# A change to a kernel

A Trainium2 kernel in raw Bass. Each change is traced through the code before it is run; then its result is given, and at the end why.

## The inputs

From the reference program:

~~~python
kernel_name = 'mk_flamingo_gated_d1_seqx_r4_69a3da'
~~~

The reference program's inputs, by name, type and shape:

~~~text
x: float32 [8, 256, 1024]
ctx_4096: float32 [8, 256, 1024]
g_xattn: float32 [1]
g_ffn: float32 [1]
L0_xattn_Wt: float32 [256, 256]
L0_xattn_Wp: float32 [256, 256]
L0_xattn_Wg: float32 [256, 256]
L0_xattn_Wz: float32 [256, 32]
L0_xattn_gn_w: float32 [256]
L0_xattn_gn_b: float32 [256]
L0_ffn_A_w: float32 [512, 1024]
L0_ffn_B_w: float32 [1024, 512]
L0_ffn_Wq_w: float32 [16, 1024]
L0_ffn_keys: float32 [64, 16]
~~~

## The kernel

This version passes the check below. Parts that the changes do not touch are left out, as marked.

~~~python
# ... lines 1 to 6 stand in the diff
    ALU = mybir.AluOpType
    ACT = mybir.ActivationFunctionType
    NB, C, D = x.shape
    P = 128
    T = C // P
    HALF = 512
    NH = D // HALF
    GROUP = Wz.shape[1]
    GPT = P // GROUP
    NN = A_w.shape[0]
    NE, RD = keys.shape
    RANK = NN // NE
    KD = D // P
    KN = NN // P
    ZC = NN + NE
    ZH = ZC // 2
    E0 = ZH // RANK
    E1 = NE - E0
    EPS = 1e-5
    FFN_SCALE = 32 / 16
    TAKEN = -3.0e38
    USES = T * NH
# ... lines 29 to 41 left out
    with ExitStack() as stack:
        def sb(name, shape, dt=f32):
            return stack.enter_context(nc.sbuf_tensor(name, shape, dt))
        def sem(name):
            return stack.enter_context(nc.semaphore(name))
        def sems(name, n):
            return [sem(f"{name}{i}") for i in range(n)]
# ... lines 49 to 52 left out
        Wu_hi, Wu_lo = sb("Wu_hi", [P, T, C], f32r), sb("Wu_lo", [P, T, C], f32r)
        x_sb, c_sb = sb("x_sb", [P, T, D]), sb("c_sb", [P, T, D])
        c_hi, c_lo = sb("c_hi", [P, T, D], f32r), sb("c_lo", [P, T, D], f32r)
        q_hi, q_lo = sb("q_hi", [P, T, D], f32r), sb("q_lo", [P, T, D], f32r)
        ln_sb = sb("ln_sb", [P, T, D])
        uw_sb = sb("uw_sb", [P, T, D])
        xt_sb = sb("xt_sb", [P, T, D])
        res_sb = sb("res_sb", [P, T, D])
        o_sb = sb("o_sb", [P, T, D])
        g_sb = sb("g_sb", [P, 2, HALF])
        hT_hi, hT_lo = sb("hT_hi", [P, T, KD * P], f32r), sb("hT_lo", [P, T, KD * P], f32r)
        zg_sb = sb("zg_sb", [P, T, NN])
# ... lines 65 to 88 stand in the diff
        wt_nat = o_sb[:, 1, 0:half].rearrange("p (t c) -> p t c", t=T)
        wz_nat = o_sb[:, 1, half:half + T * P].rearrange("p (t m) -> p t m", t=T)
        wz_in_rows = o_sb[:, 1, half + T * P:half + T * P + T * GROUP].rearrange("p (t i) -> p t i", t=T)
        wq_nat = zg_sb[0:RD, :, :].rearrange("r t n -> r (t n)")
        keys_nat = g_sb[0:NE, 0, 0:RD]
        wzT = g_sb[:, 1, 0:T * P].rearrange("p (t o) -> p t o", t=T)
        keysT = g_sb[0:RD, 1, T * P:T * P + NE]
        lots = [stage[:, :], res_sb[:, 0, :], res_sb[:, 1, :]]
        N_LOTS = KN + KD // 2
        z_ps = [stack.enter_context(nc.psum_tensor(f"z_ps{i}", [P, HALF], f32)) for i in range(2)]
        t_ps = [stack.enter_context(nc.psum_tensor(f"t_ps{i}", [P, HALF], f32)) for i in range(2)]
        w_ps = [stack.enter_context(nc.psum_tensor(f"w_ps{i}", [P, HALF], f32)) for i in range(4)]
        x_in, c_in, c_in_first, gates_in = sem("x_in"), sem("c_in"), sem("c_in_first"), sem("gates_in")
        wz_in, wt_in = sem("wz_in"), sem("wt_in")
        wp_in, wg_in, keys_in, wq_in, gn_in = sem("wp_in"), sem("wg_in"), sem("keys_in"), sem("wq_in"), sem("gn_in")
        lot_in = sems("lot_in", N_LOTS)
        o_free = sems("o_free", T)
        pool_set, consts, wz_blocks, tanh_done, c_scaled, c_lo_first = (
            sem("pool_set"), sem("consts"), sem("wz_blocks"), sem("tanh_done"), sem("c_scaled"),
            sem("c_lo_first"))
        prep_done, prep_hi, prep_lo = sem("prep_done"), sem("prep_hi"), sem("prep_lo")
        x_var, x_rstd, xt_done, q_done, q_hi_s, q_lo_s = (
            sem("x_var"), sem("x_rstd"), sem("xt_done"), sems("q_done", T), sems("q_hi_s", T), sem("q_lo_s"))
        c_hi_s, c_lo_s = sems("c_hi_s", T), sem("c_lo_s")
        u_done, u_copied = sems("u_done", USES), sems("u_copied", USES)
        g_done, g_copied = sems("g_done", USES), sems("g_copied", USES)
# ... lines 115 to 121 stand in the diff
            sems("z_done", T), sems("max_done", T), sems("exp_done", T), sems("zg_done", T))
        zT_done, zT_hi_s, zT_lo_s = sems("zT_done", T), sems("zT_hi_s", T), sems("zT_lo_s", T)
        out_done, out_added = sems("out_done", USES), sems("out_added", USES)
        dve_step = sem("dve_step")
        stack.enter_context(nc.allow_non_contiguous_dma(reason="norm weights and gates: a few hundred bytes"))
        block = stack.enter_context(nc.Block())
        SMALL = ["wz", "keys", "wu", "router", "wg", "wp"]
# ... lines 129 to 139 left out
        def groups_after_pg(k, i):
            n = after_u[-1] + 2 * k + i
            return [n] if n < n_late else []
# ... lines 143 to 147 left out
        def prep_dest(n):
            kind, i, g = PREP[n]
            ps = prep_bank(n)
# ... lines 151 to 161 left out
            if kind == "router":
                cols = slice(NN, NN + NE)
# ... lines 164 to 171 left out
        def _(sp):
            sp.dma_start(wz_in_rows, Wz.rearrange("(t p) i -> p t i", p=P)).then_inc(wz_in, 16)
            sp.dma_start(wt_nat, Wt.rearrange("(t p) c -> p t c", p=P)).then_inc(wt_in, 16)
            sp.dma_start(c_sb[:, 0, :], sample(c_v, 0)[:, 0, :]).then_inc(c_in_first, 16)
            sp.dma_start(c_sb[:, 1:T, :], sample(c_v, 0)[:, 1:T, :]).then_inc(c_in, 16)
            sp.dma_start(wg_nat, Wg.rearrange("(t p) c -> p t c", p=P)).then_inc(wg_in, 16)
            sp.dma_start(wp_nat, Wp.rearrange("(t p) c -> p t c", p=P)).then_inc(wp_in, 16)
            sp.dma_start(x_sb[:, :, :], sample(x_v, 0)).then_inc(x_in, 16)
            def load_lot(j):
                place = lots[j % len(lots)]
                if j >= len(lots):
                    sp.wait_ge(prep_done, LOT_DONE[j - len(lots)])
                if j < KN:
                    sp.dma_start(place, a_v[j]).then_inc(lot_in[j], 16)
                else:
                    sp.dma_start(place.rearrange("p (t n) -> p t n", t=2), b_v[j - KN]).then_inc(lot_in[j], 16)
            for j in range(len(lots)):
                load_lot(j)
            sp.dma_start(gates[:, 0:1], g_xattn.partition_broadcast(P)).then_inc(gates_in, 16)
            sp.dma_start(gates[:, 1:2], g_ffn.partition_broadcast(P)).then_inc(gates_in, 16)
            sp.dma_start(gnw[:, :], gn_w.rearrange("(t p) -> p t", p=P)).then_inc(gn_in, 16)
            sp.dma_start(gnb[:, :], gn_b.rearrange("(t p) -> p t", p=P)).then_inc(gn_in, 16)
# ... lines 194 to 200 stand in the diff
            def store(b, n):
                for t in range(T):
                    sp.wait_ge(out_added[NH * t + NH - 1], n + 1)
                    sp.dma_start(tile_of(o_v, b, t), o_sb[:, t, :]).then_inc(o_free[t], 16)
            load(1, 1)
            with sp.Fori(0, NB - 2) as b:
                load(b + 2, sp.snap(b + 2))
                store(b, b + 1)
            store(NB - 2, NB - 1)
            for k in range(USES):
                t, h = divmod(k, NH)
                cols = slice(h * HALF, (h + 1) * HALF)
                sp.wait_ge(out_added[k], NB + 1)
                sp.dma_start(o_v[NB - 1, t][:, cols], o_sb[:, t, cols]).then_inc(o_free[t], 16)
            for t in range(T):
                sp.wait_ge(o_free[t], 16 * (NB + NH))
        @block.gpsimd
# ... lines 218 to 224 stand in the diff
                pool.wait_ge(c_hi_s[t], n)
                if t == 0:
                    pool.wait_ge(p_done[USES - 1], prev)
                return pool.tensor_tensor(c_lo[:, t, :], c_sb[:, t, :], c_hi[:, t, :].bitcast(f32), ALU.subtract)
            def x_root(n):
                pool.wait_ge(x_var, n)
                pool.tensor_tensor(x_rs[:, :], x_ve[:, :], minus_half[:, :], ALU.pow).then_inc(x_rstd, 1)
            def query_low(n):
                for t in range(T):
                    pool.wait_ge(q_hi_s[t], n)
                    last = pool.tensor_tensor(q_lo[:, t, :], ln_sb[:, t, :], q_hi[:, t, :].bitcast(f32),
                                              ALU.subtract)
                last.then_inc(q_lo_s, 1)
# ... lines 238 to 247 stand in the diff
            for k in range(USES):
                t, h = divmod(k, NH)
                at = (slice(None), t, slice(h * HALF, (h + 1) * HALF))
# ... lines 251 to 269 stand in the diff
            act.dma_start(wq_nat, Wq).then_inc(wq_in, 16)
            def prep(n):
                src, hi, lo = prep_dest(n)
                act.wait_ge(prep_done, n + 1)
                act.activation(hi, src, ACT.Copy).then_inc(prep_hi, 1)
            def ctx_hi(n, prev):
                if prev is None:
                    act.wait_ge(c_in_first, 16)
                else:
                    act.wait_ge(c_in, act_c_in)
                    act.wait_ge(p_done[USES - 1], prev)
                for t in range(T):
                    if prev is None and t > 0:
                        act.wait_ge(c_in, 16)
                    act.activation(c_hi[:, t, :], c_sb[:, t, :], ACT.Copy).then_inc(c_hi_s[t], 1)
            def query_hi(n):
                for t in range(T):
# ... lines 287 to 301 stand in the diff
                    act.wait_ge(p_reduced[k - 2], n)
                act.activation(g_sb[:, k % 2, :], w_ps[2 * (k % 2)][:, :], ACT.Copy).then_inc(g_copied[k], 1)
            def hT_high(t, n):
                for g in range(2):
                    k = 2 * t + g
                    act.wait_ge(hT_done[k], n)
                    act.activation(hT_hi[:, t, g * HALF:(g + 1) * HALF], t_ps[g][:, :], ACT.Copy)\
                       .then_inc(hT_hi_s[k], 1)
            def zT_high(t, n):
                act.wait_ge(zT_done[t], n)
                act.activation(zT_hi[:, t, :], t_ps[0][:, :], ACT.Copy).then_inc(zT_hi_s[t], 1)
            def exps(t, n):
                act.wait_ge(max_done[t], n)
                act.activation(ex[:, :], sc[:, :], ACT.Exp, bias=neg_max[:, 0:1]).then_inc(exp_done[t], 1)
            def scale_ctx(k):
                t, h = divmod(k, NH)
                at = (slice(None), t, slice(h * HALF, (h + 1) * HALF))
                if k == 0:
                    act.wait_ge(tanh_done, 1)
                act.activation(xt_sb[at], c_sb[at], ACT.Copy, scale=tg[:, 0:1]).then_inc(c_scaled, 1)
            for n in range(n_first - 1):
                prep(n)
# ... lines 324 to 332 stand in the diff
            act.activation(tg[:, :], gates[:, :], ACT.Tanh).then_inc(tanh_done, 1)
            for k in range(USES):
                g_copy(k, 1)
                for i in range(2):
                    for n in groups_after_pg(k, i):
# ... lines 338 to 366 stand in the diff
            exps(1, NB)
            zT_high(1, NB)
        @block.vector
        def _(dve):
            steps = [0]
            def step(instruction):
                instruction.then_inc(dve_step, 1)
                steps[0] += 1
            def settle():
                dve.wait_ge(dve_step, steps[0])
            def fresh_steps():
                settle()
                dve.sem_clear(dve_step)
                steps[0] = 0
            def prep(n):
                src, hi, lo = prep_dest(n)
                dve.wait_ge(prep_hi, n + 1)
                if lo is None:
                    dve.engine_nop().then_inc(prep_lo, 1)
                    return
                last = dve.tensor_tensor(lo, src, hi.bitcast(f32), ALU.subtract)
                if n < n_late:
                    last.then_inc(prep_lo, 1)
                else:
                    last.then_inc(out_added[n - n_late], 1)
            def x_stats(n, n_dma):
                dve.wait_ge(x_in, n_dma)
                for t in range(T):
                    for h in range(NH):
                        step(dve.bn_stats(x_st[:, t, 6 * h:6 * h + 6], x_sb[:, t, h * HALF:(h + 1) * HALF]))
                settle()
                for t in range(T):
                    step(dve.bn_aggr(x_mv[:, t, :], x_st[:, t, :]))
                settle()
                dve.tensor_scalar(x_ve[:, :], x_mv[:, :, 1], EPS, None, ALU.add).then_inc(x_var, 1)
            def x_plus_ctx(n, n_dma):
# ... lines 403 to 420 stand in the diff
                dve.tensor_scalar(neg_max[:, :], top_a[:, 0:1], -1.0, None, ALU.mult).then_inc(max_done[t], 1)
                step(dve.match_replace(sc1[:, :], top_a[:, :], sc[:, :], TAKEN))
                settle()
                step(dve.max(top_b[:, :], sc1[:, :]))
                settle()
                step(dve.match_replace(sc2[:, :], top_b[:, :], sc1[:, :], TAKEN))
                settle()
                dve.wait_ge(exp_done[t], n)
                step(dve.scalar_tensor_tensor(eg[:, :], sc2[:, :], TAKEN, ex[:, :], ALU.is_equal, ALU.mult,
                                              accum_out=g_sum[:, :]))
# ... lines 431 to 440 stand in the diff
                k = 2 * t + g
                at = (slice(None), t, slice(g * HALF, (g + 1) * HALF))
                dve.wait_ge(hT_hi_s[k], n)
                dve.tensor_tensor(hT_lo[at], t_ps[g][:, :], hT_hi[at].bitcast(f32), ALU.subtract)\
                   .then_inc(hT_lo_s[k], 1)
            def hT_low(t, n):
                for g in range(2):
                    hT_low_part(t, g, n)
            def zT_low(t, n):
# ... lines 450 to 466 stand in the diff
                dve.wait_ge(mean_read, n)
                step(dve.tensor_tensor(u_dev[:, :], u_mv[:, :, 0], g_mean[:, :], ALU.subtract))
                settle()
# ... lines 470 to 475 stand in the diff
                dve.wait_ge(g_copied[k], n)
                if h > 0:
                    dve.wait_ge(p_reduced[k - 1], n)
                dve.wait_ge(p_done[k], n)
                dve.tensor_tensor_reduce(out=g_sb[:, k % 2, :], in0=w_ps[2 * (k % 2) + 1][:, :],
                                         in1=g_sb[:, k % 2, :], scale=1.0,
                                         scalar=0.0 if h == 0 else att_half[:, t:t + 1],
                                         op0=ALU.mult, op1=ALU.add, accum_out=into).then_inc(p_reduced[k], 1)
            def slopes(n):
                dve.wait_ge(va_sum, n)
                dve.tensor_copy(va[:, :], t_ps[1][:, 0:2 * T]).then_inc(va_read, 1)
                dve.wait_ge(va_read, n)
                step(dve.scalar_tensor_tensor(a2[:, :], va[:, 0:T], float(GROUP * GROUP), va[:, 0:T],
                                              ALU.mult, ALU.mult))
                step(dve.scalar_tensor_tensor(att[:, :], va[:, 0:T], float(GROUP), gnw_t[:, :],
                                              ALU.mult, ALU.mult))
                settle()
                for t in range(T):
                    last = dve.tensor_scalar(y_ve[:, t:t + 1], a2[:, t:t + 1], va[:, T + t:T + t + 1], EPS,
                                             ALU.mult, ALU.add)
                last.then_inc(y_var, 1)
# ... lines 497 to 535 stand in the diff
                cols = slice(h * HALF, (h + 1) * HALF)
                if h == 0:
                    dve.wait_ge(o_free[t], n_dma)
                if k == 0:
                    dve.wait_ge(res_done, n)
                dve.wait_ge(out_done[k], n)
                dve.scalar_tensor_tensor(o_sb[:, t, cols], w_ps[k][:, :], tg2[:, 0:1], res_sb[:, t, cols],
                                         ALU.mult, ALU.add).then_inc(out_added[k], 1)
# ... lines 544 to 550 left out
            for g in range(GPT):
                rows = slice(g * GROUP, g * GROUP + GROUP)
                last = dve.tensor_copy(wz_nat[rows, :, rows], wz_in_rows[rows, :, :])
            last.then_inc(wz_blocks, 1)
            for n in range(n_first - 1):
                prep(n)
            for t in range(T):
                dve.wait_ge(c_hi_s[t], 1)
                dve.tensor_tensor(c_lo[:, t, :], c_sb[:, t, :], c_hi[:, t, :].bitcast(f32), ALU.subtract)\
                   .then_inc(c_lo_first if t == 0 else c_lo_s, 1)
            prep(n_first - 1)
            x_stats(1, 16)
            for k in range(USES):
                for n in groups_after_u(k):
# ... lines 565 to 576 stand in the diff
            step(dve.tensor_scalar(gnb_t[:, :], gnb[:, :], tg[:, 0:1], None, ALU.mult))
            step(dve.tensor_scalar(tg2[:, :], tg[:, 1:2], FFN_SCALE, None, ALU.mult))
            for k in range(USES):
                if k > 0:
                    for n in groups_after_pg(k, 0):
                        prep(n)
                reduce_pg(k, 1)
                if k == MEANS_AT[0]:
                    group_deviation(1)
# ... lines 586 to 592 stand in the diff
            finish_attention(1, late_groups)
# ... lines 594 to 604 stand in the diff
                for k in range(USES):
                    reduce_pg(k, m)
                    if k == 1:
                        zT_low(1, n)
                finish_attention(m, lambda k: add_out(k, n, n_dma))
# ... lines 610 to 616 stand in the diff
            for k in range(USES):
                add_out(k, NB, 16 * NB)
                if k == 0:
                    zT_low(1, NB)
        @block.tensor
        def _(pe):
            def prep(n):
                kind, i, g = PREP[n]
                ps = prep_bank(n)
                if n >= n_late:
                    k = n - n_late
                    pe.wait_ge(g_copied[USES - 2 + k // 2] if k % 2 == 0 else p_reduced[USES - 2 + k // 2], 1)
                elif n >= 2:
                    pe.wait_ge(prep_lo, n - 1)
                if kind in ("wp", "wg"):
                    nat, arrived = (wp_nat, wp_in) if kind == "wp" else (wg_nat, wg_in)
                    pe.wait_ge(arrived, 16)
                    for o in range(T):
                        for c in range(T):
                            last = pe.transpose(ps[:, c * C + o * P:c * C + o * P + P],
                                                nat[:, o, c * P:c * P + P], ident[:, :])
                elif kind == "wz":
                    pe.wait_ge(wz_blocks, 1)
                    for o in range(T):
                        last = pe.transpose(ps[:, o * P:o * P + P], wz_nat[:, o, :], ident[:, :])
                elif kind == "wu":
                    pe.wait_ge(wt_in, 16)
                    pe.wait_ge(prep_hi, SMALL.index("wz") + 1)
                    for o in range(T):
                        for c in range(T):
                            last = pe.matmul(ps[:, c * C + o * P:c * C + o * P + P],
                                             wt_nat[:, o, c * P:c * P + P], wzT[:, o, :], start=True, stop=True)
                elif kind == "keys":
                    pe.wait_ge(keys_in, 16)
                    last = pe.transpose(ps[0:RD, 0:NE], keys_nat, ident[0:NE, 0:NE])
                elif kind == "router":
                    pe.wait_ge(wq_in, 16)
                    pe.wait_ge(prep_hi, SMALL.index("keys") + 1)
                    for k in range(KD):
                        last = pe.matmul(ps[:, k * NE:k * NE + NE], wq_nat[:, k * P:k * P + P], keysT,
                                         start=True, stop=True)
                elif kind == "a":
                    pe.wait_ge(lot_in[i], 16)
                    for k in range(4):
                        d = (4 * g + k) * P
                        last = pe.transpose(ps[:, k * P:k * P + P], lots[i % len(lots)][:, d:d + P], ident[:, :])
                else:
                    j = KN + i // 2
                    pe.wait_ge(lot_in[j], 16)
                    for k in range(KN):
# ... lines 667 to 686 stand in the diff
                    first = 2 * (k % 2)
                    pe.wait_ge(u_copied[first] if k < 2 else g_copied[k - 2], n)
                    product(w_ps[first][:, :], Wg_hi, Wg_lo, c_hi, c_lo, k, g_done[k])
                    between(k, 0)
                    if k == 0:
                        pe.wait_ge(q_lo_s, n)
                    pe.wait_ge(u_copied[first + 1] if k < 2 else p_reduced[k - 2], n)
                    product(w_ps[first + 1][:, :], Wp_hi, Wp_lo, q_hi, q_lo, k, p_done[k])
                    between(k, 1)
            def group_means(n):
                pe.wait_ge(u_stats, n)
                pe.matmul(t_ps[1][:, 0:T], group_mean[:, :], u_mv[:, :, 0], start=True, stop=True)\
                  .then_inc(mean_sum, 1)
            def group_att_var(n):
                pe.wait_ge(mean_read, n)
                pe.wait_ge(p_reduced[USES - 1], n)
                pe.matmul(t_ps[1][:, 0:2 * T], group_mean[:, :], att_var[:, :], start=True, stop=True)\
# ... lines 704 to 716 stand in the diff
                        pe.wait_ge(hT_lo_s[2 * t + k // 4], n)
                    row = slice(k * P, k * P + P)
                    for h, w in ((hT_hi, A_hi), (hT_hi, A_lo), (hT_lo, A_hi)):
                        for i in range(2):
                            last = pe.matmul(banks[i][:, 0:ZH], h[:, t, row], w[:, k, i * ZH:(i + 1) * ZH],
                                             start=(k == 0 and h is hT_hi and w is A_hi),
                                             stop=(k == KD - 1 and h is hT_lo))
                    if k == 3 and middle:
                        middle()
                last.then_inc(z_done[t], 1)
            def zT(t, n):
                pe.wait_ge(zg_done[t], n)
                for k in range(KN):
                    last = pe.transpose(t_ps[0][:, k * P:k * P + P], zg_sb[:, t, k * P:k * P + P], ident[:, :])
                last.then_inc(zT_done[t], 1)
            def out_product(k, n, middle=None):
                t, h = divmod(k, NH)
                cols = slice(h * HALF, (h + 1) * HALF)
                pe.wait_ge(zT_lo_s[t], n)
                for j in range(KN):
                    row = slice(j * P, j * P + P)
                    for z, w in ((zT_hi, B_hi), (zT_hi, B_lo), (zT_lo, B_hi)):
                        last = pe.matmul(w_ps[k][:, :], z[:, t, row], w[:, j, cols],
                                         start=(j == 0 and z is zT_hi and w is B_hi),
                                         stop=(j == KN - 1 and z is zT_lo))
                    if j == KN // 2 - 1 and middle:
                        middle()
                last.then_inc(out_done[k], 1)
# ... lines 745 to 753 left out
            def prep_after_pg(k, i):
                if (k, i) == MEANS_AT:
                    pe.wait_ge(prep_lo, groups_after_pg(2, 0)[-1] + 1)
# ... lines 757 to 759 left out
                for n in groups_after_pg(k, i):
                    prep(n)
            pg_products(1, prep_after_pg)
            pe.wait_ge(prep_lo, n_late)
# ... lines 764 to 775 stand in the diff
                pe.wait_ge(zg_done[0], n)
                z_product(1, n)
                pe.wait_ge(hT_lo_s[3], n)
                group_means(m)
                def between(k, i):
                    if (k, i) == (2, 0):
                        pe.wait_ge(zT_lo_s[0], n)
                        zT(1, n)
                pg_products(m, between)
                pe.wait_ge(g_copied[2], m)
                out_product(0, n, lambda: group_att_var(m))
# ... lines 787 to 808 stand in the diff
                pe.wait_ge(hT_lo_s[2], NB)
                zT(0, NB)
            z_product(1, NB, first_gated, banks=w_ps[NH:USES])
            for k in range(NH):
                pe.wait_ge(out_added[k], NB)
                out_product(k, NB, (lambda: zT(1, NB)) if k == 1 else None)
            for k in range(NH, USES):
# ... lines 816 to 833 left out
~~~

## The check

Each version is built for the chip and then run in the instruction-level simulator with its race detector on. The run must end, and the outputs must be finite and agree with the reference within bounds. A version can fail by a data race, a semaphore race, a deadlock, NaN or inf, wrong values, a read of memory that it has not written, or a refusal by the build. The simulator fills memory that was never written with NaN and refuses most reads of bytes that still belong to an earlier tile.

## Change 1, to the kernel above

~~~diff
--- before.py
+++ after.py
@@ -1,6 +1,7 @@
 import concourse.bass as bass
 from concourse import mybir
 from contextlib import ExitStack
+import math
 def flamingo_block(nc, x, ctx, g_xattn, g_ffn, Wt, Wp, Wg, Wz, gn_w, gn_b, A_w, B_w, Wq, keys, out):
     f32 = mybir.dt.float32
     f32r = mybir.dt.float32r
@@ -65,24 +66,25 @@
         zT_hi, zT_lo = sb("zT_hi", [P, T, KN * P], f32r), sb("zT_lo", [P, T, KN * P], f32r)
         stage = sb("stage", [P, D])
         ident, group_mean = sb("ident", [P, P]), sb("group_mean", [P, P])
-        minus_half = sb("minus_half", [P, T])
+        minus_half, minus_mean, eps = sb("minus_half", [P, T]), sb("minus_mean", [P, T]), sb("eps", [P, T])
         gates, tg, tg2 = sb("gates", [P, 2]), sb("tg", [P, 2]), sb("tg2", [P, 1])
         gnw, gnb = sb("gnw", [P, T]), sb("gnb", [P, T])
         gnw_t, gnb_t = sb("gnw_t", [P, T]), sb("gnb_t", [P, T])
         x_st, x_mv = sb("x_st", [P, T, NH * 6]), sb("x_mv", [P, T, 2])
         x_ve, x_rs = sb("x_ve", [P, T]), sb("x_rs", [P, T])
         u_st, u_mv = sb("u_st", [P, T, NH * 6]), sb("u_mv", [P, T, 2])
-        w_st, w_mv = sb("w_st", [P, T, NH * 6]), sb("w_mv", [P, T, 2])
+        xt_sum, neg_xt, neg_u = sb("xt_sum", [P, T]), sb("neg_xt", [P, T]), sb("neg_u", [P, T])
+        w_sq, kappa0 = sb("w_sq", [P, T]), sb("kappa0", [P, T])
         w_ve, w_rs = sb("w_ve", [P, T]), sb("w_rs", [P, T])
         g_mean, u_dev = sb("g_mean", [P, T]), sb("u_dev", [P, T])
         att_half, att_var = sb("att_half", [P, T]), sb("att_var", [P, 2 * T])
         va, att, a2 = sb("va", [P, 2 * T]), sb("att", [P, T]), sb("a2", [P, T])
         y_ve, y_rs = sb("y_ve", [P, T]), sb("y_rs", [P, T])
-        slope, shift = sb("slope", [P, T]), sb("shift", [P, T])
+        slope, kappa = sb("slope", [P, T]), sb("kappa", [P, T])
         sc, sc1, sc2 = sb("sc", [P, NE]), sb("sc1", [P, NE]), sb("sc2", [P, NE])
         top_a, top_b, neg_max = sb("top_a", [P, 8]), sb("top_b", [P, 8]), sb("neg_max", [P, 1])
         ex, eg = sb("ex", [P, NE]), sb("eg", [P, NE])
-        g_sum, g_rec = sb("g_sum", [P, 1]), sb("g_rec", [P, 1])
+        g_sum, g_rec, g_scale = sb("g_sum", [P, 1]), sb("g_rec", [P, 1]), sb("g_scale", [P, 1])
         half = T * C
         wp_nat = o_sb[:, 0, 0:half].rearrange("p (t c) -> p t c", t=T)
         wg_nat = o_sb[:, 0, half:2 * half].rearrange("p (t c) -> p t c", t=T)
@@ -115,7 +117,9 @@
         p_done, p_reduced = sems("p_done", USES), sems("p_reduced", USES)
         u_stats, mean_sum, mean_read = sem("u_stats"), sem("mean_sum"), sem("mean_read")
         va_sum, va_read, y_var, y_rstd = sem("va_sum"), sem("va_read"), sem("y_var"), sem("y_rstd")
-        w_var, w_rstd, h_done = sems("w_var", T), sems("w_rstd", T), sems("h_done", 2 * T)
+        xt_summed, xt_mid, u_mean, pool_step = sem("xt_summed"), sem("xt_mid"), sems("u_mean", T), sem("pool_step")
+        w_done, w_squared, w_rstd = sems("w_done", T), sem("w_squared"), sem("w_rstd")
+        kappa_done = sem("kappa_done")
         hT_done, hT_hi_s, hT_lo_s = sems("hT_done", 2 * T), sems("hT_hi_s", 2 * T), sems("hT_lo_s", 2 * T)
         res_done = sem("res_done")
         z_done, max_done, exp_done, zg_done = (
@@ -194,7 +198,8 @@
             for j in range(len(lots), N_LOTS):
                 load_lot(j)
             def load(b, n_prev):
-                sp.wait_ge(xt_done, n_prev)
+                sp.wait_ge(xt_summed, n_prev)
+                sp.wait_ge(q_done[T - 1], n_prev)
                 sp.wait_ge(c_lo_s, n_prev)
                 sp.dma_start(x_sb[:, :, :], sample(x_v, b)).then_inc(x_in, 16)
                 sp.dma_start(c_sb[:, :, :], sample(c_v, b)).then_inc(c_in, 16)
@@ -218,7 +223,9 @@
         def _(pool):
             pool.memset(ident[:, :], 0.0).then_inc(pool_set, 1)
             pool.memset(minus_half[:, :], -0.5).then_inc(pool_set, 1)
-            pool.wait_ge(pool_set, 2)
+            pool.memset(minus_mean[:, :], -1.0 / D).then_inc(pool_set, 1)
+            pool.memset(eps[:, :], EPS).then_inc(pool_set, 1)
+            pool.wait_ge(pool_set, 4)
             pool.affine_select(out=ident[:, :], in_=ident[:, :], compare_op=ALU.not_equal, fill=1.0,
                                base=0, pattern=[[-1, P]], channel_multiplier=1).then_inc(consts, 1)
             def ctx_low(t, n, prev):
@@ -238,10 +245,20 @@
             def y_root(n):
                 pool.wait_ge(y_var, n)
                 pool.tensor_tensor(y_rs[:, :], y_ve[:, :], minus_half[:, :], ALU.pow).then_inc(y_rstd, 1)
-            def w_root(t, n):
-                pool.wait_ge(w_var[t], n)
-                pool.tensor_tensor(w_rs[:, t:t + 1], w_ve[:, t:t + 1], minus_half[:, t:t + 1],
-                                   ALU.pow).then_inc(w_rstd[t], 1)
+            def xt_center(n):
+                pool.wait_ge(xt_summed, n)
+                pool.tensor_tensor(neg_xt[:, :], xt_sum[:, :], minus_mean[:, :], ALU.mult).then_inc(pool_step, 1)
+                pool.wait_ge(pool_step, 1)
+                for t in range(T):
+                    last = pool.tensor_scalar(xt_sb[:, t, :], xt_sb[:, t, :], 1.0, neg_xt[:, t:t + 1],
+                                              ALU.mult, ALU.add)
+                last.then_inc(xt_mid, 1)
+            def w_root(n):
+                pool.wait_ge(w_squared, T * n if isinstance(n, int) else pool_w_squared)
+                pool.tensor_tensor(w_ve[:, :], w_sq[:, :], eps[:, :], ALU.add).then_inc(pool_step, 1)
+                pool.wait_ge(pool_step, 2)
+                pool.tensor_tensor(w_rs[:, :], w_ve[:, :], minus_half[:, :], ALU.pow).then_inc(w_rstd, 1)
+                pool.sem_clear(pool_step)
             x_root(1)
             query_low(1)
             pool.wait_ge(x_in, 16)
@@ -251,19 +268,20 @@
                 pool.wait_ge(c_scaled, k + 1)
                 last = pool.tensor_tensor(xt_sb[at], xt_sb[at], x_sb[at], ALU.add)
             last.then_inc(xt_done, 1)
+            xt_center(1)
             y_root(1)
-            w_root(0, 1)
             def next_attention(n, m):
                 ctx_low(0, m, n)
-                w_root(1, n)
+                w_root(n)
+                x_root(m)
                 ctx_low(1, m, n).then_inc(c_lo_s, 1)
-                x_root(m)
+                xt_center(m)
                 query_low(m)
                 y_root(m)
-                w_root(0, m)
             with pool.Fori(0, NB - 1) as b:
+                pool_w_squared = pool.snap(T * b + T)
                 next_attention(pool.snap(b + 1), pool.snap(b + 2))
-            w_root(1, NB)
+            w_root(NB)
         @block.scalar
         def _(act):
             act.dma_start(keys_nat, keys).then_inc(keys_in, 16)
@@ -287,15 +305,22 @@
                     act.wait_ge(q_done[t], n)
                     act.activation(q_hi[:, t, :], ln_sb[:, t, :], ACT.Copy).then_inc(q_hi_s[t], 1)
             def residual(n):
-                act.wait_ge(h_done[2 * T - 1], n)
+                act.wait_ge(kappa_done, n)
                 act.wait_ge(out_added[USES - 1], n)
                 for t in range(T):
-                    last = act.activation(res_sb[:, t, :], uw_sb[:, t, :], ACT.Identity, bias=shift[:, t:t + 1])
+                    last = act.activation(res_sb[:, t, :], uw_sb[:, t, :], ACT.Identity, bias=kappa[:, t:t + 1])
                 last.then_inc(res_done, 1)
+            def w_square(t, n):
+                act.wait_ge(w_done[t], n)
+                act.wait_ge(p_done[USES - 1], n)
+                act.activation(q_hi[:, t, :], uw_sb[:, t, :], ACT.Square, scale=1.0 / math.sqrt(D),
+                               accum_out=w_sq[:, t:t + 1]).then_inc(w_squared, 1)
             def u_copy(k, n):
                 t, h = divmod(k, NH)
                 act.wait_ge(u_done[k], n)
-                act.activation(uw_sb[:, t, h * HALF:(h + 1) * HALF], w_ps[k][:, :], ACT.Copy).then_inc(u_copied[k], 1)
+                act.wait_ge(u_mean[t], n)
+                act.activation(uw_sb[:, t, h * HALF:(h + 1) * HALF], w_ps[k][:, :], ACT.Identity,
+                               bias=neg_u[:, t:t + 1]).then_inc(u_copied[k], 1)
             def g_copy(k, n):
                 act.wait_ge(g_done[k], n)
                 if k >= 2:
@@ -324,9 +349,11 @@
             ctx_hi(1, None)
             prep(n_first - 1)
             for k in range(USES):
-                u_copy(k, 1)
                 for n in groups_after_u(k):
                     prep(n)
+                if k % NH == NH - 1:
+                    for j in range(k - NH + 1, k + 1):
+                        u_copy(j, 1)
                 if k == 1:
                     query_hi(1)
             act.wait_ge(gates_in, 32)
@@ -338,29 +365,38 @@
                         prep(n)
                     if k < NH:
                         scale_ctx(2 * k + i)
+            act.wait_ge(xt_done, 1)
+            for t in range(T):
+                last = act.activation(hT_hi[:, t, :], xt_sb[:, t, :], ACT.Copy, accum_out=xt_sum[:, t:t + 1])
+            last.then_inc(xt_summed, 1)
             for n in range(n_late, len(PREP)):
                 prep(n)
-            hT_high(0, 1)
+            for t in range(T):
+                w_square(t, 1)
+                hT_high(t, 1)
             def ffn_and_next(n, m):
                 ctx_hi(m, n)
                 residual(n)
-                hT_high(1, n)
                 exps(0, n)
+                act.wait_ge(hT_done[2 * T - 1], n)
                 act.wait_ge(res_done, n)
-                for k in range(USES):
+                for k in range(NH):
+                    u_copy(k, m)
+                query_hi(m)
+                for k in range(NH, USES):
                     u_copy(k, m)
                 zT_high(0, n)
-                query_hi(m)
                 exps(1, n)
                 for k in range(USES):
                     g_copy(k, m)
                     if k == 2:
                         zT_high(1, n)
-                hT_high(0, m)
+                for t in range(T):
+                    w_square(t, m)
+                    hT_high(t, m)
             with act.Fori(0, NB - 1) as b:
                 act_c_in = act.snap(16 * b + 32)
                 ffn_and_next(act.snap(b + 1), act.snap(b + 2))
-            hT_high(1, NB)
             residual(NB)
             exps(0, NB)
             zT_high(0, NB)
@@ -403,18 +439,19 @@
                 dve.wait_ge(c_in, n_dma)
                 for t in range(T):
                     last = dve.scalar_tensor_tensor(xt_sb[:, t, :], c_sb[:, t, :], tg[:, 0:1], x_sb[:, t, :],
-                                                    ALU.mult, ALU.add)
-                last.then_inc(xt_done, 1)
+                                                    ALU.mult, ALU.add, accum_out=xt_sum[:, t:t + 1])
+                last.then_inc(xt_summed, 1)
             def query(n, prev):
                 dve.wait_ge(x_rstd, n)
                 if prev is not None:
-                    dve.wait_ge(hT_done[2 * T - 1], prev)
+                    dve.wait_ge(q_lo_s, prev)
                 for t in range(T):
                     dve.tensor_scalar(ln_sb[:, t, :], x_sb[:, t, :], x_mv[:, t, 0:1], x_rs[:, t:t + 1],
                                       ALU.subtract, ALU.mult).then_inc(q_done[t], 1)
             def gate(t, n, banks=z_ps):
+                dve.wait_ge(w_rstd, n)
                 dve.wait_ge(z_done[t], n)
-                step(dve.tensor_copy(sc[:, :], banks[1][:, ZH - NE:ZH]))
+                step(dve.tensor_scalar(sc[:, :], banks[1][:, ZH - NE:ZH], w_rs[:, t:t + 1], None, ALU.mult))
                 settle()
                 step(dve.max(top_a[:, :], sc[:, :]))
                 settle()
@@ -431,10 +468,12 @@
                 settle()
                 step(dve.reciprocal(g_rec[:, :], g_sum[:, :]))
                 settle()
+                step(dve.tensor_tensor(g_scale[:, :], g_rec[:, :], w_rs[:, t:t + 1], ALU.mult))
+                settle()
                 for i, (e, k) in enumerate(((0, E0), (E0, E1))):
                     last = dve.scalar_tensor_tensor(
                         zg_sb[:, t, e * RANK:(e + k) * RANK].rearrange("p (e r) -> p e r", r=RANK),
-                        banks[i][:, 0:k * RANK].rearrange("p (e r) -> p e r", r=RANK), g_rec[:, :],
+                        banks[i][:, 0:k * RANK].rearrange("p (e r) -> p e r", r=RANK), g_scale[:, :],
                         eg[:, e:e + k].unsqueeze(2).to_broadcast([P, k, RANK]), ALU.mult, ALU.mult)
                 last.then_inc(zg_done[t], 1)
             def hT_low_part(t, g, n):
@@ -450,17 +489,17 @@
                 dve.wait_ge(zT_hi_s[t], n)
                 dve.tensor_tensor(zT_lo[:, t, :], t_ps[0][:, :], zT_hi[:, t, :].bitcast(f32), ALU.subtract)\
                    .then_inc(zT_lo_s[t], 1)
-            def u_statistics(n, halfway=lambda: None):
-                for k in range(USES):
-                    if k == NH:
-                        halfway()
-                    t, h = divmod(k, NH)
-                    dve.wait_ge(u_copied[k], n)
-                    step(dve.bn_stats(u_st[:, t, 6 * h:6 * h + 6], uw_sb[:, t, h * HALF:(h + 1) * HALF]))
-                settle()
-                for t in range(T):
-                    last = dve.bn_aggr(u_mv[:, t, :], u_st[:, t, :])
-                last.then_inc(u_stats, 1)
+            def u_statistics(t, n):
+                for h in range(NH):
+                    k = NH * t + h
+                    dve.wait_ge(u_done[k], n)
+                    step(dve.bn_stats(u_st[:, t, 6 * h:6 * h + 6], w_ps[k][:, :]))
+                settle()
+                step(dve.bn_aggr(u_mv[:, t, :], u_st[:, t, :]))
+                settle()
+                dve.tensor_scalar(neg_u[:, t:t + 1], u_mv[:, t, 0:1], -1.0, None, ALU.mult).then_inc(u_mean[t], 1)
+                if t == T - 1:
+                    dve.engine_nop().then_inc(u_stats, 1)
             def group_deviation(n):
                 dve.wait_ge(mean_sum, n)
                 dve.tensor_copy(g_mean[:, :], t_ps[1][:, 0:T]).then_inc(mean_read, 1)
@@ -470,6 +509,8 @@
                 step(dve.tensor_tensor(a2[:, :], u_dev[:, :], u_dev[:, :], ALU.mult))
                 settle()
                 step(dve.tensor_tensor(att_var[:, T:2 * T], a2[:, :], u_mv[:, :, 1], ALU.add))
+                dve.wait_ge(xt_mid, n)
+                step(dve.tensor_tensor(kappa0[:, :], gnb_t[:, :], neg_xt[:, :], ALU.subtract))
             def reduce_pg(k, n):
                 t, h = divmod(k, NH)
                 into = att_half[:, t:t + 1] if h == 0 else att_var[:, t:t + 1]
@@ -497,39 +538,25 @@
                 dve.wait_ge(y_rstd, n)
                 step(dve.tensor_tensor(slope[:, :], att[:, :], y_rs[:, :], ALU.mult))
                 settle()
-            def w_tile(t, meanwhile=None):
-                step(dve.scalar_tensor_tensor(uw_sb[:, t, :], uw_sb[:, t, :], slope[:, t:t + 1], xt_sb[:, t, :],
-                                              ALU.mult, ALU.add))
-                settle()
-                for h in range(NH):
-                    if meanwhile:
-                        meanwhile(h)
-                    step(dve.bn_stats(w_st[:, t, 6 * h:6 * h + 6], uw_sb[:, t, h * HALF:(h + 1) * HALF]))
-                settle()
-                step(dve.bn_aggr(w_mv[:, t, :], w_st[:, t, :]))
-                settle()
-                dve.tensor_scalar(w_ve[:, t:t + 1], w_mv[:, t, 1:2], EPS, None, ALU.add).then_inc(w_var[t], 1)
-            def shifts():
-                step(dve.tensor_tensor(shift[:, :], g_mean[:, :], slope[:, :], ALU.mult))
-                settle()
-                step(dve.tensor_tensor(shift[:, :], gnb_t[:, :], shift[:, :], ALU.subtract))
-            def h_tile(t, n):
-                dve.wait_ge(w_rstd[t], n)
-                dve.wait_ge(q_lo_s, n)
-                for h in range(NH):
-                    cols = slice(h * HALF, (h + 1) * HALF)
-                    dve.tensor_scalar(ln_sb[:, t, cols], uw_sb[:, t, cols], w_mv[:, t, 0:1], w_rs[:, t:t + 1],
-                                      ALU.subtract, ALU.mult).then_inc(h_done[NH * t + h], 1)
+            def w_tile(t, n):
+                for k in range(NH * t, NH * t + NH):
+                    dve.wait_ge(u_copied[k], n)
+                dve.scalar_tensor_tensor(uw_sb[:, t, :], uw_sb[:, t, :], slope[:, t:t + 1], xt_sb[:, t, :],
+                                         ALU.mult, ALU.add).then_inc(w_done[t], 1)
+            def offsets():
+                step(dve.tensor_tensor(kappa[:, :], u_dev[:, :], slope[:, :], ALU.mult))
+                settle()
+                dve.tensor_tensor(kappa[:, :], kappa[:, :], kappa0[:, :], ALU.add).then_inc(kappa_done, 1)
             def finish_attention(n, add=lambda k: None):
                 slopes(n)
-                w_tile(0)
-                shifts()
+                for t in range(T):
+                    w_tile(t, n)
+                offsets()
                 add(0)
-                h_tile(0, n)
                 add(1)
-                w_tile(1, lambda g: hT_low_part(0, g, n))
+                hT_low(0, n)
                 add(2)
-                h_tile(1, n)
+                hT_low(1, n)
                 add(3)
             def add_out(k, n, n_dma):
                 t, h = divmod(k, NH)
@@ -565,12 +592,12 @@
                     prep(n)
                 if k == 0:
                     query(1, None)
-            for n in groups_after_pg(0, 0):
-                prep(n)
-            def second_group():
-                for n in groups_after_pg(0, 1):
+                if k == NH - 1:
+                    u_statistics(0, 1)
+            u_statistics(T - 1, 1)
+            for i in range(2):
+                for n in groups_after_pg(0, i):
                     prep(n)
-            u_statistics(1, second_group)
             dve.wait_ge(gn_in, 32)
             dve.wait_ge(tanh_done, 1)
             step(dve.tensor_scalar(gnw_t[:, :], gnw[:, :], tg[:, 0:1], None, ALU.mult))
@@ -586,7 +613,6 @@
                 if k > 0:
                     for n in groups_after_pg(k, 1):
                         prep(n)
-            dve.wait_ge(xt_done, 1)
             def late_groups(k):
                 for n in {2: range(n_late, len(PREP) - 1), 3: [len(PREP) - 1]}.get(k, []):
                     prep(n)
@@ -594,11 +620,11 @@
             fresh_steps()
             def ffn_and_next(n, m, n_dma, m_dma):
                 x_stats(m, m_dma)
-                hT_low(1, n)
+                x_plus_ctx(m, m_dma)
                 gate(0, n)
+                u_statistics(0, m)
                 query(m, n)
-                x_plus_ctx(m, m_dma)
-                u_statistics(m)
+                u_statistics(1, m)
                 zT_low(0, n)
                 gate(1, n)
                 group_deviation(m)
@@ -610,7 +636,6 @@
                 fresh_steps()
             with dve.Fori(0, NB - 1) as b:
                 ffn_and_next(dve.snap(b + 1), dve.snap(b + 2), dve.snap(16 * b + 16), dve.snap(16 * b + 32))
-            hT_low(1, NB)
             gate(0, NB)
             zT_low(0, NB)
             gate(1, NB, w_ps[NH:USES])
@@ -667,20 +692,23 @@
                         at = (i % 2) * NN + k * P
                         last = pe.transpose(ps[:, k * P:k * P + P], lots[j % len(lots)][:, at:at + P], ident[:, :])
                 last.then_inc(prep_done, 1)
-            def product(ps, w_hi, w_lo, v_hi, v_lo, k, ins, second_tile=None):
+            def product(ps, w_hi, w_lo, v_hi, v_lo, k, ins, lows=None):
                 t, h = divmod(k, NH)
                 rows, cols = slice(t * P, t * P + P), slice(h * HALF, (h + 1) * HALF)
-                passes = [(w, v, c) for c in range(T) for w, v in ((w_hi, v_hi), (w_hi, v_lo), (w_lo, v_hi))]
+                passes = [(w, v_hi, c) for c in range(T) for w in (w_hi, w_lo)] + [(w_hi, v_lo, c) for c in range(T)]
                 for i, (w, v, c) in enumerate(passes):
-                    if second_tile and i == len(passes) // T:
-                        second_tile()
+                    if lows and v is v_lo:
+                        lows(c)
                     last = pe.matmul(ps, w[:, c, rows], v[:, c, cols], start=(i == 0), stop=(i == len(passes) - 1))
                 last.then_inc(ins, 1)
             def u_product_first(between):
-                pe.wait_ge(c_lo_first, 1)
+                def lows(c):
+                    pe.wait_ge(c_lo_first if c == 0 else c_lo_s, 1)
+                pe.wait_ge(prep_lo, SMALL.index("wu") + 1)
+                for t in range(T):
+                    pe.wait_ge(c_hi_s[t], 1)
                 for k in range(USES):
-                    product(w_ps[k][:, :], Wu_hi, Wu_lo, c_hi, c_lo, k, u_done[k],
-                            (lambda: pe.wait_ge(c_lo_s, 1)) if k == 0 else None)
+                    product(w_ps[k][:, :], Wu_hi, Wu_lo, c_hi, c_lo, k, u_done[k], lows if k == 0 else None)
                     between(k)
             def pg_products(n, between):
                 for k in range(USES):
@@ -704,13 +732,16 @@
                   .then_inc(va_sum, 1)
             def hT(t, n):
                 for g in range(2):
-                    pe.wait_ge(h_done[2 * t + g], n)
+                    if g == 0:
+                        pe.wait_ge(w_done[t], n)
+                        if t > 0:
+                            pe.wait_ge(hT_lo_s[0], n)
+                    else:
+                        pe.wait_ge(va_read if t == 0 else hT_lo_s[1], n)
                     for k in range(4):
                         d = (4 * g + k) * P
-                        last = pe.transpose(t_ps[g][:, k * P:k * P + P], ln_sb[:, t, d:d + P], ident[:, :])
+                        last = pe.transpose(t_ps[g][:, k * P:k * P + P], uw_sb[:, t, d:d + P], ident[:, :])
                     last.then_inc(hT_done[2 * t + g], 1)
-                    if g == 0:
-                        pe.wait_ge(va_read if t == 0 else hT_lo_s[1], n)
             def z_product(t, n, middle=None, banks=z_ps):
                 for k in range(KD):
                     if k % 4 == 0:
@@ -764,12 +795,10 @@
             group_att_var(1)
             for n in range(n_late, len(PREP)):
                 prep(n)
-            hT(0, 1)
+            for t in range(T):
+                hT(t, 1)
             def ffn_and_next(n, m):
-                def second_tile():
-                    pe.wait_ge(hT_lo_s[0], n)
-                    hT(1, n)
-                z_product(0, n, second_tile)
+                z_product(0, n)
                 u_product_next(n, m)
                 pe.wait_ge(hT_lo_s[2], n)
                 zT(0, n)
@@ -787,22 +816,19 @@
                 pe.wait_ge(p_reduced[2], m)
                 out_product(1, n)
                 pe.wait_ge(g_copied[3], m)
-                out_product(2, n)
-                pe.wait_ge(zT_lo_s[1], n)
-                hT(0, m)
+                out_product(2, n, lambda: hT(0, m))
                 pe.wait_ge(p_reduced[3], m)
-                out_product(3, n)
+                out_product(3, n, lambda: hT(1, m))
             def u_product_next(n, m):
-                pe.wait_ge(c_lo_s, m)
+                for t in range(T):
+                    pe.wait_ge(c_hi_s[t], m)
                 for k in range(USES):
                     pe.wait_ge(out_added[k], n)
-                    product(w_ps[k][:, :], Wu_hi, Wu_lo, c_hi, c_lo, k, u_done[k])
+                    product(w_ps[k][:, :], Wu_hi, Wu_lo, c_hi, c_lo, k, u_done[k],
+                            (lambda c: pe.wait_ge(c_lo_s, m)) if k == 0 else None)
             with pe.Fori(0, NB - 1) as b:
                 ffn_and_next(pe.snap(b + 1), pe.snap(b + 2))
-            def last_second_tile():
-                pe.wait_ge(hT_lo_s[0], NB)
-                hT(1, NB)
-            z_product(0, NB, last_second_tile)
+            z_product(0, NB)
             for k in range(NH, USES):
                 pe.wait_ge(out_added[k], NB)
             def first_gated():
~~~

### Trace

1. Hunks in order.
- Import `math`; small new tensors `minus_mean, eps, xt_sum, neg_xt, neg_u, w_sq, kappa0, kappa, g_scale`; `w_st, w_mv, shift` removed.
- Semaphores: new `xt_summed, xt_mid, u_mean, pool_step, w_done, w_squared, kappa_done`, single `w_rstd`; `w_var, h_done` removed.
- SP `load`: waits `xt_summed`, `q_done[T-1]` instead of `xt_done`.
- Pool: two memsets, `xt_center` (`neg_xt`, `xt_sb` in place), `w_root(n)` with `pool_step` and `sem_clear`; loop reordered.
- ACT: `residual` with `kappa`; `w_square` writes `q_hi`, `w_sq`; `u_copy` with bias `neg_u`; prologue row sum into `hT_hi`, `xt_sum`; loop reordered.
- DVE: `x_plus_ctx` accumulates `xt_sum`; `query` waits `q_lo_s`; `gate` scales by `w_rs`; `u_statistics` reads `w_ps`; `kappa0`; `w_tile`, `offsets`; both `hT_low` move into `finish_attention`; `xt_done` wait removed.
- PE: pass order in `product`; `hT` reads `uw_sb`, new waits, placed inside `out_product(2)` and `(3)`; `pe.wait_ge(zT_lo_s[1], n)` removed.

2. Sizes. `hT` covers 8 blocks of 128, so D=1024, NH=2; four `w_ps` banks give USES=4, T=2.

3. `pool_step`. Prologue: `xt_center(1)` raises it to 1, waits 1. Trip b=0: `w_root(1)` raises 2, waits 2, clears; `xt_center(2)` raises 1. Each trip repeats, and `w_root(NB)` finds 1 and goes to 2. Both increments are waited on by Pool before the clear. `w_squared` gains 2 per sample; waits are 2b+2 and 2·NB. Counts agree.

4. `xt_sb`, `xt_sum`, `neg_xt`. Prologue: Pool adds → `xt_done` → ACT sums → `xt_summed`=1 → `xt_center` → `xt_mid` → DVE waits in `group_deviation`, before `w_tile`. Can that wait hang? DVE waits at `k == MEANS_AT[0]`; ACT sums after its `g_copy` loop. `g_copy(3)` needs `p_reduced[1]` and preps of group (2,·) need `prep_done`. `prep_after_pg` at MEANS_AT waits on `groups_after_pg(2, 0)`, which suggests k≥2; the definition is left out. With k=3 all of DVE's preps through group (3,0) come first, and ACT's row sum does not need the later ones. No cycle is shown. In the loop, `x_plus_ctx(m)` rewrites `xt_sb` after `w_tile(n)` and `fresh_steps`; `w_tile` is not a step, but `hT_low(1)` waits `hT_hi_s`←`hT_done`←`w_done[1]`. Closed. Pool rewrites `neg_xt` after `xt_summed` m, later than the stepped `kappa0` read.

5. `w_ps[k]` read by DVE then ACT. `u_copy` waits `u_mean[t]`, raised after both `bn_stats` of tile t settled; no bank is shared at once. PE overwrites after `u_copied[first]`, `u_copied[first+1]` for k=0,1, covering banks 0–3. `neg_u` of m is written after `u_done` m, long after `u_copied` n was waited in `w_tile`.

6. `uw_sb`. `u_copy(m)` overwrites it. Readers: `residual(n)` (wait `res_done`), `hT` (wait `hT_done[3]`, PE completes in order), `w_square(n)` (`gate(0,n)` waits `w_rstd` before `u_statistics` raises `u_mean`). `residual` waits `kappa_done`, raised after both `w_tile` on DVE; ACT itself waited `w_done[t]` in `w_square`. Closed.

7. `q_hi` as scratch. `w_square(t,n)` waits `p_done[3]`; Pool's `query_low(n)` read precedes `q_lo_s`, which PE waits before the p products. `query_hi(m)` follows `q_done` m, issued after `gate(0,n)`, hence after `w_squared`. `ln_sb` rewrite waits `q_lo_s` prev, which follows `q_hi_s`. The output dtype f32r with `accum_out` is new for ACT; the Trainium skill does not say it is refused, so this stays a small open risk.

8. `x_sb`, `c_sb` reload. `load` waits `xt_summed`, `q_done[1]`, `c_lo_s`. For sample 1 `xt_summed` follows `xt_done`, covering Pool's reads and `scale_ctx`. `c_lo_s` m follows `c_hi_s[1]`. Covered.

9. `w_rs`, `w_sq`. `w_root(m)` waits `w_squared` m ← `w_done` m, after DVE's `gate(1,n)` whose `w_rs` reads are settled. `w_square(m)` follows `w_done` m, after `gate(0,n)` waited `w_rstd` n. Ordered.

10. `t_ps[0]` in the loop. `zT(1,n)` writes it; ACT `zT_high(1,n)` and DVE `zT_low(1,n)` read it. Does `hT(0,m)` overwrite early now that the `zT_lo_s[1]` wait is gone? It sits inside `out_product(2,n)`, t=1, whose first line is `pe.wait_ge(zT_lo_s[t], n)`. Closed. `hT(1,m)` g=0 waits `hT_lo_s[0]`; `zT(0,n)` waits `hT_lo_s[2]`. `t_ps[1]`: g=1 waits `va_read`, then `hT_lo_s[1]`; `group_means(m)` waits `hT_lo_s[3]`.

11. `hT_hi/hT_lo` rewrite for m. Reader `z_product(·,n)` precedes `hT(m)` on PE, and `hT_high` waits `hT_done`. The prologue scratch write of `hT_hi` precedes `xt_summed`→`xt_mid`→`w_done`→`hT_done`→`hT_high`. `hT_hi` has its own allocation.

12. Loop deadlock. DVE: slopes, w_tile×2, offsets, add(0), add(1), hT_low(0), add(2), hT_low(1), add(3). PE: `out_product(0)` (holds `va_sum`), (1), (2) with `hT(0,m)` needing `w_done[0]`, `va_read`; `out_done[2]`; (3) with `hT(1,m)` needing `hT_lo_s[0]`, `[1]`, which need ACT `w_square(0)`, `hT_high(0)`. All available. `hT_low(1)` needs `hT_done[2,3]`, issued mid-product. Earlier: `x_plus_ctx(m)` needs load m, gated on sample n. `gate(0,n)` needs `w_root(n)`, behind `ctx_low(0,m)` needing `ctx_hi(m)`, ACT's first act. `residual(n)` waits `out_added[3]`≥n, met in the previous `finish_attention`. `u_product_next` k=0 needs `c_lo_s` m: Pool passes `x_root(m)` (after `x_stats`). `u_statistics(0,m)`, `query(m)`, `u_statistics(1,m)` match ACT's u_copy 0,1, `query_hi`, u_copy 2,3. Pool `y_root(m)` needs `slopes`. No cycle.

13. Prologue tail. PE: late preps, then `hT(0,1)`, `hT(1,1)`. DVE: `hT_low(0,1)` comes before `late_groups(2)`. PE late preps wait `g_copied`/`p_reduced`, not `prep_lo`, so PE reaches `hT(0,1)`; ACT preps wait only `prep_done`. `hT(1,1)` needs `hT_low(0,1)`, reachable. Late preps index `out_added[n - n_late]` and wait on `w_ps` releases; `prep_bank` is left out. `pe.wait_ge(prep_lo, n_late)` frees `t_ps` beforehand.

14. Prologue head. ACT does preps after u(k) before `u_copy`; DVE does the same preps before `u_statistics(0,1)`. PE prep n needs `prep_lo` n−1, delivered by DVE before it blocks on `u_done`. `pg_products` k=0 needs `u_copied[0]`, `[1]` and `q_lo_s`; group (0,0) preps follow the first product; DVE reaches them after `u_statistics(1,1)`. Runs through.

15. `offsets`. `kappa` is rewritten for m while `residual(n)` read it: ACT waited `res_done` before `u_copy(m)`, which `w_tile(m)` waits. `kappa0` is settled by later `settle`. `u_stats` rides an `engine_nop` after the settled `bn_aggr`, so `u_mv` is complete.

16. Values. Old: w = u·s + xt, res = w − g_mean·s + gnb_t. New: w' = (u−ū)s + xt − x̄t, zero mean; kappa = (ū−g_mean)s + gnb_t + x̄t; the sum equals the old res. Square of w'/√D summed is the variance; `w_rs` scales scores and z per row, z rows being the partitions of tile t. Equal. The `accum_out` sum in `scalar_tensor_tensor` with op1 add matches a row sum.

17. Weighing. No race, cycle or count mismatch follows from the printed lines. The riskiest new access is `hT(0,m)` writing `t_ps[0]` after the removed wait, closed by `pe.wait_ge(zT_lo_s[t], n)` in `out_product`. Residual risks: the unseen MEANS_AT, the `sem_clear` on Pool, f32r outputs with accumulators. The version is expected to pass.

Verdict before the run: it passes the check (chance of passing: 66 in 100).

### Result

The version passed the check. It also gave the right result on a Trainium2 chip.

## Why change 1 passed

A near version failed with a data race:

~~~text
RaceCondition: Single-core race (core 0)
READ(Wu_lo) without proper synchronization with prior op WRITE(Wu_lo) which is DVE instruction #13, but this READ is only synchronized with DVE instructions through #12.
Prior Instruction I-406 : DVE TensorTensor wait:S[prep_hi]>=3 out=[dt.float32r@Wu_lo_set:[[512, 128], [1, 512]]] in=[dt.float32@t_ps0_set:[[512, 128], [1, 512]], dt.float32@Wu_hi_set:[[512, 128], [1, 512]]] op=AluOpType.subtract  update:S[prep_lo]++1
[cut]
~~~

From that version to this one:

~~~diff
--- before.py
+++ after.py
@@ -705,4 +705,5 @@
                 def lows(c):
                     pe.wait_ge(c_lo_first if c == 0 else c_lo_s, 1)
+                pe.wait_ge(prep_lo, SMALL.index("wu") + 1)
                 for t in range(T):
                     pe.wait_ge(c_hi_s[t], 1)
~~~

The weak place is the first read of `Wu_lo` in `u_product_first`. Before the change PE began with `pe.wait_ge(c_lo_first, 1)`. DVE raises that semaphore after `for n in range(n_first - 1): prep(n)`, which likely includes the "wu" group (`n_first` is left out), so the wait also covered `Wu_lo`.

The change moves that wait into `lows` and reorders `passes`. With T = 2 there are six passes. `Wu_lo` is read in the second and fourth, and `lows` first runs at the fifth. The new opening waits on `c_hi_s[t]` come from ACT and do not cover DVE's write.

The line `pe.wait_ge(prep_lo, SMALL.index("wu") + 1)` closes the gap. "wu" has index 2, so PE waits for 3. The message matches: I-406 waits `prep_hi>=3`, writes `Wu_lo` and increments `prep_lo`. It is DVE instruction #13, and without the line the read is synchronized only through #12. The message is cut before naming the reader, which is likely the second matmul of `product` for k = 0.

The rule comes from the Trainium skill, "Trainium Architecture — The Big Picture": engines run in parallel and are ordered only by semaphores. The message applies it here. The near version on a chip: not run.

The trace in hindsight. The reasons are incomplete, though: no step traces `Wu_lo`. Step 1 lists the new pass order but neither the moved `c_lo_first` wait nor the added `prep_lo` wait, and step 14 tests the prologue head only for deadlock. Step 17 names `hT(0,m)` as riskiest. Step 10 closes that correctly with `pe.wait_ge(zT_lo_s[t], n)`, but the near version broke at `Wu_lo`.

Steps 10 and 12 carried most of the forecast. Step 4 rested on a guess about `MEANS_AT`, and step 13 on the left-out `prep_bank`. The pass and the chip result settle those two, the `sem_clear` on `pool_step`, and the f32r outputs with `accum_out`.

To carry over. When a wait is moved later or the passes of an accumulation are reordered, list every operand now read ahead of the wait, and check whether that wait was also covering earlier writes by the engine that raises it. Each such operand needs a wait ahead of its read that covers its producer's write, for example one on its producer's semaphore with the count recomputed.
